# A change to a kernel

A Trainium2 kernel in Tile for eight cores. Each change is traced through the code before it is run; then its result is given, and at the end why.

## The inputs

From the reference program:

~~~python
kernel_name = 'mk_adj_resnorm_d4_adj_r2_2de0ff'
~~~

The reference program's inputs, by name, type and shape, before any split over the cores:

~~~text
x: bfloat16 [8, 1024, 128]
adj: bfloat16 [1024, 1024]
L0_gnn_W: bfloat16 [128, 128]
L0_gnn_b_lin: bfloat16 [128]
L0_gnn_b: bfloat16 [128]
L1_gnn_W1: bfloat16 [128, 256]
L1_gnn_W2: bfloat16 [256, 512]
L1_gnn_W3: bfloat16 [512, 128]
L2_gnn_W1: bfloat16 [256, 128]
L2_gnn_b1: bfloat16 [256]
L2_gnn_g1: bfloat16 [256]
L2_gnn_be1: bfloat16 [256]
L2_gnn_W2: bfloat16 [128, 256]
L2_gnn_b2: bfloat16 [128]
L2_gnn_g2: bfloat16 [128]
L2_gnn_be2: bfloat16 [128]
L3_gnn_W: bfloat16 [128, 384]
~~~

## The kernel

This version passes the check below. Lines that stand in the diff are not repeated here, as marked.

~~~python
import numpy as np
import concourse.bass as bass
import concourse.tile as tile
from concourse import mybir
BF = mybir.dt.bfloat16
F = mybir.dt.float32
U32 = mybir.dt.uint32
# ... lines 8 to 18 stand in the diff
    PSUM = bass.MemoryType.PSUM
    pid = PE.partition_id()
    def mm(o, l, r, start, stop, skip=False):
        return PE.matmul(o, l, r, start=start, stop=stop, skip_group_check=skip)
    def sl(c, w=512):
        return slice(c * w, c * w + w)
    with tc.tile_pool(name="cst", bufs=1) as cst:
        sbg = tc.tile_pool(name="sb0", bufs=1, side="right")
# ... lines 27 to 33 stand in the diff
        POOL.tensor_scalar(nident[:], ident[:], -2.0 ** 60, 0.0, ALU.mult, ALU.add)
        ones = cst.tile([128, 128], BF, name="ones")
        DVE.memset(ones[:], 1.0)
        epst = cst.tile([128, 1], F, name="epst")
        DVE.memset(epst[:], EPS)
        xn = cst.tile([128, 8, 128], BF, name="xn")
        nc.sync.dma_start(out=xn[:], in_=ins["x"][0].rearrange("(p t) c -> p t c", t=8))
        W0 = cst.tile([128, 128], BF, name="W0")
        nc.scalar.dma_start(out=W0[:], in_=ins["L0_gnn_W"][:, :])
        def col(name, key, k, eng):
# ... lines 44 to 57 stand in the diff
        nc.sync.dma_start(out=W2[:], in_=ins["L1_gnn_W2"].rearrange("(k p) h -> p k h", p=128))
        W3 = cst.tile([128, 4, 128], BF, name="W3")
        nc.sync.dma_start(out=W3[:], in_=ins["L1_gnn_W3"].rearrange("(k p) h -> p k h", p=128))
        B1 = cst.tile([128, 2, 128], BF, name="B1")
        nc.sync.dma_start(out=B1[:], in_=ins["L2_gnn_W1"].rearrange("(k p) h -> p k h", p=128))
        B2 = cst.tile([128, 256], BF, name="B2")
        nc.sync.dma_start(out=B2[:], in_=ins["L2_gnn_W2"][:, :])
        WQ = cst.tile([128, 384], BF, name="WQ")
        nc.sync.dma_start(out=WQ[:], in_=ins["L3_gnn_W"][:, :])
        g1 = col("g1", "L2_gnn_g1", 2, nc.sync)
# ... lines 68 to 96 stand in the diff
        x3 = cst.tile([128, 8, 128], BF, name="x3")
# ... lines 98 to 106 stand in the diff
            def bank2():
                return ps.tile([128, 1024], F, name="bank2", bufs=2)
            pb = bank(BF)
            for t in range(8):
                PE.transpose(pb[:, 128 * t:128 * t + 128], xn[:, t, :], ident[:])
            xT = sb.tile([128, 128, 8], BF, name="xT")
            pbv = pb[:].rearrange("c (t p) -> c p t", t=8)
            DVE.tensor_copy(xT[:, 0:64, :], pbv[:, 0:64, :])
            ACT.copy(xT[:, 64:128, :], pbv[:, 64:128, :])
            xTf = xT[:].rearrange("c p t -> c (p t)")
            hT = sb.tile([128, 1024], BF, name="hT")
            for c in range(2):
                p = bank()
                mm(p[:], W0[:], xTf[:, sl(c)], True, True)
                if c == 0:
# ... lines 122 to 300 stand in the diff
                al = sb.tile([128, 8, K * 3], F, name=f"ball{tag}")
                gather(al[:], st[:].rearrange("p k s -> p (k s)"), "bn" + tag)
                mv = sb.tile([128, K, 2], F, name=f"bmv{tag}")
                for k in range(K):
                    DVE.bn_aggr(mv[:, k, :], al[:, :, 3 * k:3 * k + 3])
                rs = sb.tile([128, K], F, name=f"brs{tag}")
# ... lines 307 to 321 stand in the diff
            DVE.tensor_tensor(tb[:], wr[:], mv[:, :, 0], ALU.subtract)
            DVE.tensor_tensor(sc[:], rs[:], g1[:], ALU.mult)
# ... lines 324 to 361 stand in the diff
                p = bank()
                for j in range(4):
# ... lines 364 to 371 stand in the diff
        sb = sbg.__enter__()
        with tc.tile_pool(name="pl3", bufs=1, space=PSUM, reuse_waits="tile") as ps:
# ... lines 374 to 412 stand in the diff
~~~

## The check

Each version is built for the chip and then run in the instruction-level simulator with its race detector on. The run must end, and the outputs must be finite and agree with the reference within bounds. A version can fail by a data race, a semaphore race, a deadlock, NaN or inf, wrong values, a read of memory that it has not written, or a refusal by the build. The simulator fills memory that was never written with NaN and refuses most reads of bytes that still belong to an earlier tile. Tile gives a tile its slot at its first write; tiles of one tag take their slots in the order in which the code first writes them, while other ready work may be reordered; a deadlock over slots is found when the kernel is built.

## Change 1, to the kernel above

~~~diff
--- before.py
+++ after.py
@@ -8,11 +8,15 @@
 AF = mybir.ActivationFunctionType
 ALU = mybir.AluOpType
 AX = mybir.AxisListType
+ET = mybir.EngineType
 EPS = 1e-5
 GROUPS = [list(range(8))]
 def input_shard_spec():
     return {"x": (("core_a", "core_b", "hbm"), None, None)}
 def kernel(tc, ins, outs):
+    with tc.manual_schedule(engines={ET.PE, ET.Activation, ET.DVE, ET.Pool, ET.SP}):
+        body(tc, ins, outs)
+def body(tc, ins, outs):
     nc = tc.nc
     out = outs[0]
     PE, ACT, DVE, POOL = nc.tensor, nc.scalar, nc.vector, nc.gpsimd
@@ -27,7 +31,7 @@
         sb = sbg.__enter__()
         ACT.preload_act_table_set("natural_log_exp_and_others")
         ident = cst.tile([128, 128], BF, name="ident")
-        POOL.memset(ident[:], 1.0)
+        DVE.memset(ident[:], 1.0)
         POOL.affine_select(out=ident[:], in_=ident[:], compare_op=ALU.is_equal, fill=0.0, base=0,
                            pattern=[[-1, 128]], channel_multiplier=1)
         nident = cst.tile([128, 128], BF, name="nident")
@@ -44,14 +48,15 @@
             t = cst.tile([128, k], BF, name=name)
             eng.dma_start(out=t[:], in_=ins[key].rearrange("(k p) -> p k", p=128))
             return t
-        blin = col("blin", "L0_gnn_b_lin", 1, nc.scalar)
         A = [cst.tile([128, 1024], BF, name=f"A{t}") for t in range(8)]
         av = ins["adj"].rearrange("(p t) m -> p t m", t=8)
-        for t in range(8):
+        nc.sync.dma_start(out=A[0][:], in_=av[:, 0, :])
+        blin = col("blin", "L0_gnn_b_lin", 1, nc.scalar)
+        for t in range(1, 8):
             nc.sync.dma_start(out=A[t][:], in_=av[:, t, :])
         brow = cst.tile([128, 2, 128], BF, name="brow")
-        POOL.dma_start(out=brow[:, 0, :], in_=ins["L0_gnn_b_lin"].rearrange("(o c) -> o c", o=1).broadcast_to([128, 128]))
-        POOL.dma_start(out=brow[:, 1, :], in_=ins["L0_gnn_b"].rearrange("(o c) -> o c", o=1).broadcast_to([128, 128]))
+        nc.sync.dma_start(out=brow[:, 0, :], in_=ins["L0_gnn_b_lin"].rearrange("(o c) -> o c", o=1).broadcast_to([128, 128]))
+        nc.sync.dma_start(out=brow[:, 1, :], in_=ins["L0_gnn_b"].rearrange("(o c) -> o c", o=1).broadcast_to([128, 128]))
         W1 = cst.tile([128, 256], BF, name="W1")
         nc.sync.dma_start(out=W1[:], in_=ins["L1_gnn_W1"][:, :])
         W2 = cst.tile([128, 2, 512], BF, name="W2")
@@ -68,29 +73,11 @@
         be1 = col("be1", "L2_gnn_be1", 2, nc.sync)
         g2 = col("g2", "L2_gnn_g2", 1, nc.sync)
         be2 = col("be2", "L2_gnn_be2", 1, nc.sync)
-        def ln(z, T, res, act=(), rest=DVE):
-            st = sb.tile([128, T, 6], F, name="ln_st", bufs=2)
-            mv = sb.tile([128, T, 2], F, name="ln_mv", bufs=2)
-            rs = sb.tile([128, T], F, name="ln_rs", bufs=2)
-            for t in range(T):
-                DVE.bn_stats(st[:, t, :], z[t])
-            for t in range(T):
-                DVE.bn_aggr(mv[:, t, :], st[:, t, :])
-            ACT.activation(rs[:], mv[:, :, 1], AF.Ln, bias=epst[:])
-            ACT.activation(rs[:], rs[:], AF.Exp, scale=-0.5)
-            if act:
-                nm = sb.tile([128, T], F, name="ln_nm", bufs=2)
-                DVE.scalar_tensor_tensor(nm[:], mv[:, :, 0], -1.0, rs[:], ALU.mult, ALU.mult)
-            for t in range(T):
-                if t in act:
-                    ACT.activation(res[t], z[t], AF.Identity, bias=nm[:, t:t + 1], scale=rs[:, t:t + 1])
-                else:
-                    rest.tensor_scalar(res[t], z[t], mv[:, t, 0:1], rs[:, t:t + 1], ALU.subtract, ALU.mult)
         ATall = cst.tile([128, 8, 1024], BF, name="ATall")
         A2all = cst.tile([128, 8, 1024], BF, name="A2all")
         AT = [ATall[:, m, :] for m in range(8)]
         A2 = [A2all[:, m, :] for m in range(8)]
-        AH = [cst.tile([128, 1024], BF, name=f"AH{t}") for t in range(8)]
+        MT = [cst.tile([128, 1024], BF, name=f"MT{t}") for t in range(8)]
         x1 = cst.tile([128, 8, 128], BF, name="x1")
         x2 = cst.tile([128, 8, 128], BF, name="x2")
         xs = cst.tile([128, 8, 128], BF, name="xs")
@@ -98,9 +85,36 @@
         qT = cst.tile([128, 1024], BF, name="qT")
         kT = cst.tile([128, 1024], BF, name="kT")
         va = cst.tile([128, 8, 4, 33], BF, name="va")
-        POOL.memset(va[:, :, :, 32:33], 1.0)
+        DVE.memset(va[:, :, :, 32:33], 1.0)
         ha = cst.tile([128, 8, 129], BF, name="ha")
-        POOL.memset(ha[:, :, 128:129], 1.0)
+        DVE.memset(ha[:, :, 128:129], 1.0)
+        def gather(dst, src, name):
+            with tc.collective(replica_groups=GROUPS, shared_outs=[dst], sems=1, stream=name) as cc:
+                (recv,) = cc.sems
+                cc.remote_dma_broadcast_einops(dst, src, remote_sem=recv, repeat="R p f -> S p R f")
+                cc.wait_inc(recv, 16, acquire=[dst])
+        class LN:
+            def __init__(self, T):
+                self.T = T
+                self.st = sb.tile([128, T, 6], F, name="ln_st", bufs=3)
+                self.mv = sb.tile([128, T, 2], F, name="ln_mv", bufs=3)
+                self.rs = sb.tile([128, T], F, name="ln_rs", bufs=3)
+                self.nm = None
+            def stats(self, t, z):
+                DVE.bn_stats(self.st[:, t, :], z)
+            def rstd(self):
+                for t in range(self.T):
+                    DVE.bn_aggr(self.mv[:, t, :], self.st[:, t, :])
+                ACT.activation(self.rs[:], self.mv[:, :, 1], AF.Ln, bias=epst[:])
+                ACT.activation(self.rs[:], self.rs[:], AF.Exp, scale=-0.5)
+            def act_bias(self):
+                self.nm = sb.tile([128, self.T], F, name="ln_nm", bufs=3)
+                DVE.scalar_tensor_tensor(self.nm[:], self.mv[:, :, 0], -1.0, self.rs[:], ALU.mult, ALU.mult)
+            def apply(self, t, z, res, eng):
+                if eng is ACT:
+                    ACT.activation(res, z, AF.Identity, bias=self.nm[:, t:t + 1], scale=self.rs[:, t:t + 1])
+                else:
+                    eng.tensor_scalar(res, z, self.mv[:, t, 0:1], self.rs[:, t:t + 1], ALU.subtract, ALU.mult)
         with tc.tile_pool(name="ps", bufs=4, space=PSUM) as ps:
             def bank(dt=F):
                 return ps.tile([128, 512 if dt == F else 1024], dt, name="bank")
@@ -122,179 +136,289 @@
                     DVE.tensor_scalar(hT[:, sl(c)], p[:], blin[:], None, ALU.add)
                 else:
                     ACT.activation(hT[:, sl(c)], p[:], AF.Identity, bias=blin[:])
-            for c in range(2):
-                p = bank()
-                for j in range(4):
-                    t = 4 * c + j
-                    mm(p[:, sl(j, 128)], xT[:, :, t], W0[:], True, True)
-                ACT.copy(ha[:, 4 * c:4 * c + 4, 0:128], p[:].rearrange("p (t c) -> p t c", c=128))
             bsum = sb.tile([128, 128], F, name="bsum")
-            POOL.tensor_tensor(bsum[:], brow[:, 0, :], brow[:, 1, :], ALU.add)
             xb = sb.tile([128, 8, 128], F, name="xb")
             z0 = sb.tile([128, 8, 128], F, name="z")
             mx = sb.tile([128, 8], F, name="mx")
             rin = sb.tile([128, 8], F, name="rin")
-            def l0_tile(t):
-                Z = sb.tile([128, 1024], BF, name="Z", bufs=3)
-                DVE.tensor_scalar(Z[:], A[t][:], 0.0, None, ALU.is_equal)
-                Ap = sb.tile([128, 1024], BF, name="Ap", bufs=3)
-                POOL.tensor_scalar(Ap[:], A[t][:], 2.0 ** -30, 1.0, ALU.add, ALU.mult)
+            Z, Ap, P, PT, o0 = {}, {}, {}, {}, {}
+            def l0_mask(t):
+                Z[t] = sb.tile([128, 1024], BF, name="Z", bufs=4)
+                DVE.tensor_scalar(Z[t][:], A[t][:], 0.0, None, ALU.is_equal)
+            def l0_scores(t, ahead=None):
                 S = bank2()
                 for c in range(2):
                     mm(S[:, sl(c)], hT[:, t::8], hT[:, sl(c)], True, False)
                 for c in range(2):
-                    mm(S[:, sl(c)], nident[:], Z[:, sl(c)], False, True)
+                    mm(S[:, sl(c)], nident[:], Z[t][:, sl(c)], False, True)
                 T = sb.tile([128, 1024], F, name="T", bufs=2)
-                DVE.tensor_tensor_reduce(T[:], S[:], Ap[:], 1.0, -3.0e38, ALU.mult, ALU.max, mx[:, t:t + 1])
+                DVE.tensor_tensor_reduce(T[:], S[:], Ap[t][:], 1.0, -3.0e38, ALU.mult, ALU.max, mx[:, t:t + 1])
+                if ahead is not None:
+                    l0_mask(ahead)
                 nm = sb.tile([128, 1], F, name="nm", bufs=2)
                 DVE.tensor_scalar(nm[:], mx[:, t:t + 1], -1.0, None, ALU.mult)
-                P = sb.tile([128, 1024], BF, name="P", bufs=2)
-                ACT.activation(P[:], T[:], AF.Exp, bias=nm[:])
+                P[t] = sb.tile([128, 1024], BF, name="P", bufs=3)
+                ACT.activation(P[t][:], T[:], AF.Exp, bias=nm[:])
+            def l0_turn(t):
                 pp = bank(BF)
                 for m in range(8):
-                    PE.transpose(pp[:, sl(m, 128)], P[:, m::8], ident[:])
-                PT = sb.tile([128, 1024], BF, name="PT", bufs=2)
-                ACT.copy(PT[:], pp[:])
-                o = bank()
+                    PE.transpose(pp[:, sl(m, 128)], P[t][:, m::8], ident[:])
+                PT[t] = sb.tile([128, 1024], BF, name="PT", bufs=3)
+                ACT.copy(PT[t][:], pp[:])
+            def l0_pv(t):
+                o0[t] = bank()
                 for m in range(8):
-                    mm(o[:, 0:129], PT[:, sl(m, 128)], ha[:, m, :], m == 0, m == 7)
+                    mm(o0[t][:, 0:129], PT[t][:, sl(m, 128)], ha[:, m, :], m == 0, m == 7)
+            lns = [LN(4), LN(2), LN(2)]
+            where = {t: (lns[0], t) if t < 4 else (lns[t // 2 - 1], t % 2) for t in range(8)}
+            def l0_out(t):
+                o = o0[t]
                 DVE.reciprocal(rin[:, t:t + 1], o[:, 128:129])
-                POOL.tensor_tensor(xb[:, t, :], xn[:, t, :], bsum[:], ALU.add)
                 DVE.scalar_tensor_tensor(z0[:, t, :], o[:, 0:128], rin[:, t:t + 1], xb[:, t, :], ALU.mult, ALU.add)
-            def gather(dst, src, name):
-                with tc.collective(replica_groups=GROUPS, shared_outs=[dst], sems=1, stream=name) as cc:
-                    (recv,) = cc.sems
-                    cc.remote_dma_broadcast_einops(dst, src, remote_sem=recv, repeat="R p f -> S p R f")
-                    cc.wait_inc(recv, 16, acquire=[dst])
-            for t in range(4):
-                l0_tile(t)
-            p = bank(BF)
+                l, j = where[t]
+                l.stats(j, z0[:, t, :])
+                if t == 3:
+                    l.rstd()
+                    for t in range(4):
+                        l.apply(t, z0[:, t, :], x1[:, t, :], POOL)
+                elif t == 5:
+                    l.rstd()
+                    for t in range(2):
+                        l.apply(t, z0[:, 4 + t, :], x1[:, 4 + t, :], POOL if t else DVE)
+                elif t == 7:
+                    l.rstd()
+                    l.act_bias()
+                    l.apply(0, z0[:, 6, :], x1[:, 6, :], DVE)
+                    l.apply(1, z0[:, 7, :], x1[:, 7, :], ACT)
             for t in range(8):
-                PE.transpose(p[:, sl(t, 128)], A[t][:, bass.ds(pid, 128, 8)], ident[:])
-            ATm = sb.tile([128, 1024], BF, name="ATm")
-            A2m = sb.tile([128, 1024], BF, name="A2m")
-            ACT.activation(A2m[:], p[:], AF.Square)
-            DVE.tensor_scalar(ATm[:].bitcast(U32), p[:].bitcast(U32), 0, None, ALU.bitwise_or)
-            gather(A2all[:], A2m[:], "a2")
-            gather(ATall[:], ATm[:], "at")
-            for t in range(4, 8):
-                l0_tile(t)
-            for c in range(2):
-                ln([z0[:, 4 * c + j, :] for j in range(4)], 4, [x1[:, 4 * c + j, :] for j in range(4)], rest=POOL if c == 0 else DVE)
+                Ap[t] = sb.tile([128, 1024], BF, name="Ap", bufs=8)
+                POOL.tensor_scalar(Ap[t][:], A[t][:], 2.0 ** -30, 1.0, ALU.add, ALU.mult)
+            for t in range(2):
+                l0_mask(t)
+            for i in range(11):
+                if i < 8:
+                    l0_scores(i, i + 2 if i < 6 else None)
+                if i == 0:
+                    for c in range(2):
+                        p = bank()
+                        for j in range(4):
+                            t = 4 * c + j
+                            mm(p[:, sl(j, 128)], xT[:, :, t], W0[:], True, True)
+                        ACT.copy(ha[:, 4 * c:4 * c + 4, 0:128], p[:].rearrange("p (t c) -> p t c", c=128))
+                if 1 <= i < 9:
+                    l0_turn(i - 1)
+                if 2 <= i < 10:
+                    l0_pv(i - 2)
+                if i >= 3:
+                    l0_out(i - 3)
+                if i == 2:
+                    p = bank(BF)
+                    for t in range(8):
+                        PE.transpose(p[:, sl(t, 128)], A[t][:, bass.ds(pid, 128, 8)], ident[:])
+                    ATm = sb.tile([128, 1024], BF, name="ATm")
+                    A2m = sb.tile([128, 1024], BF, name="A2m")
+                    ACT.activation(A2m[:], p[:], AF.Square)
+                    DVE.tensor_scalar(ATm[:].bitcast(U32), p[:].bitcast(U32), 0, None, ALU.bitwise_or)
+                    gather(A2all[:], A2m[:], "a2")
+                    gather(ATall[:], ATm[:], "at")
+                    POOL.tensor_tensor(bsum[:], brow[:, 0, :], brow[:, 1, :], ALU.add)
+                    for t in range(8):
+                        POOL.tensor_tensor(xb[:, t, :], xn[:, t, :], bsum[:], ALU.add)
+            rsum = sb.tile([128, 8], F, name="rsum")
+            csum = sb.tile([128, 8], F, name="csum")
+            dA = sb.tile([128, 8], F, name="dA")
+            dtmp = sb.tile([128, 8, 128], BF, name="dtmp")
+            junk = sb.tile([128, 1024], BF, name="junk")
+            for t in range(8):
+                POOL.tensor_tensor(dtmp[:, t, :], A[t][:, t::8], ident[:], ALU.mult)
+            def rows(ts):
+                for t in ts:
+                    DVE.reduce_sum(rsum[:, t:t + 1], A[t][:], axis=AX.X)
+            def cols(ts):
+                for t in ts:
+                    ACT.activation(junk[:], AT[t], AF.Identity, accum_out=csum[:, t:t + 1])
+            B1T = cst.tile([128, 256], BF, name="B1T")
+            B2T = cst.tile([128, 2, 128], BF, name="B2T")
             gT = sb.tile([128, 1024], BF, name="gT")
             p2 = bank2()
-            for m in range(8):
-                for c in range(2):
-                    mm(p2[:, sl(c)], x1[:, m, :], A2[m][:, sl(c)], m == 0, m == 7)
+            for m in range(6):
+                for c in range(2):
+                    mm(p2[:, sl(c)], x1[:, m, :], A2[m][:, sl(c)], m == 0, False)
+            for c in range(2):
+                for m in (6, 7):
+                    mm(p2[:, sl(c)], x1[:, m, :], A2[m][:, sl(c)], False, m == 7)
+            rows((0, 1))
+            cols((0, 1))
             ACT.copy(gT[:, sl(0)], p2[:, sl(0)])
             DVE.tensor_copy(gT[:, sl(1)], p2[:, sl(1)])
+            p = bank(BF)
+            for k in range(2):
+                PE.transpose(p[:, sl(k, 128)], B1[:, k, :], ident[:])
+                PE.transpose(p[:, sl(2 + k, 128)], B2[:, sl(k, 128)], ident[:])
             h1 = sb.tile([128, 8, 256], BF, name="h1")
             for k in range(4):
-                p = bank()
+                pk = bank()
                 for j in range(2):
                     t = 2 * k + j
-                    mm(p[:, sl(j, 256)], gT[:, sl(t, 128)], W1[:], True, True)
+                    mm(pk[:, sl(j, 256)], gT[:, sl(t, 128)], W1[:], True, True)
                 o = h1[:, 2 * k:2 * k + 2, :].rearrange("p t c -> p (t c)")
                 if k % 2 == 0:
-                    ACT.activation(o, p[:], AF.Relu)
+                    ACT.activation(o, pk[:], AF.Relu)
                 else:
-                    DVE.tensor_scalar(o, p[:], 0.0, None, ALU.max)
+                    DVE.tensor_scalar(o, pk[:], 0.0, None, ALU.max)
+                if k == 1:
+                    ACT.copy(B1T[:], p[:, 0:256])
+                    ACT.copy(B2T[:], p[:, 256:512].rearrange("p (k c) -> p k c", c=128))
             g2T = [sb.tile([128, 1024], BF, name=f"g2T{k}") for k in range(2)]
+            pg = []
             for k in range(2):
-                p2 = bank2()
-                for m in range(8):
+                pg.append(bank2())
+                for m in range(6):
                     for c in range(2):
-                        mm(p2[:, sl(c)], h1[:, m, sl(k, 128)], A2[m][:, sl(c)], m == 0, m == 7)
-                ACT.copy(g2T[k][:, sl(0)], p2[:, sl(0)])
-                DVE.tensor_copy(g2T[k][:, sl(1)], p2[:, sl(1)])
+                        mm(pg[k][:, sl(c)], h1[:, m, sl(k, 128)], A2[m][:, sl(c)], m == 0, False)
+                for c in range(2):
+                    for m in (6, 7):
+                        mm(pg[k][:, sl(c)], h1[:, m, sl(k, 128)], A2[m][:, sl(c)], False, m == 7)
+                if k == 0:
+                    rows((2, 3))
+                    cols((2, 3, 4))
+                else:
+                    rows((4, 5, 6))
+                    cols((5, 6, 7))
+                ACT.copy(g2T[k][:, sl(0)], pg[k][:, sl(0)])
+                DVE.tensor_copy(g2T[k][:, sl(1)], pg[k][:, sl(1)])
             h2T = [sb.tile([128, 1024], BF, name=f"h2T{k}") for k in range(4)]
-            for qq in range(2):
-                pq = [bank2(), bank2()]
-                for k in range(2):
-                    for q in range(2):
-                        for c in range(2):
-                            mm(pq[q][:, sl(c)], W2[:, k, sl(2 * qq + q, 128)], g2T[k][:, sl(c)], k == 0, k == 1)
-                for q in range(2):
-                    o = h2T[2 * qq + q]
-                    ACT.activation(o[:, sl(0)], pq[q][:, sl(0)], AF.Relu)
-                    DVE.tensor_scalar(o[:, sl(1)], pq[q][:, sl(1)], 0.0, None, ALU.max)
+            pq = {}
+            def w2(q, k):
+                for c in range(2):
+                    mm(pq[q][c], W2[:, k, sl(q, 128)], g2T[k][:, sl(c)], k == 0, k == 1)
+            def relu2(q):
+                ACT.activation(h2T[q][:, sl(0)], pq[q][0], AF.Relu)
+                DVE.tensor_scalar(h2T[q][:, sl(1)], pq[q][1], 0.0, None, ALU.max)
+            def halves(t):
+                return [t[:, sl(0)], t[:, sl(1)]]
+            pq[0] = halves(bank2())
+            w2(0, 0)
+            pq[1] = [bank()[:], bank()[:]]
+            w2(1, 0)
+            w2(0, 1)
+            relu2(0)
+            w2(1, 1)
+            relu2(1)
+            pq[2] = halves(bank2())
+            w2(2, 0)
+            w2(2, 1)
+            relu2(2)
+            pq[3] = [bank()[:], bank()[:]]
+            w2(3, 0)
+            w2(3, 1)
+            relu2(3)
             s3 = sb.tile([128, 8, 128], BF, name="s3")
             for c in range(2):
                 p = bank()
-                for j in range(4):
-                    t = 4 * c + j
-                    for q in range(4):
-                        mm(p[:, sl(j, 128)], h2T[q][:, sl(t, 128)], W3[:, q, :], q == 0, q == 3)
+                for q in range(4):
+                    for j in range(4):
+                        mm(p[:, sl(j, 128)], h2T[q][:, sl(4 * c + j, 128)], W3[:, q, :], q == 0 and j == 0, q == 3, skip=True)
                 (ACT.copy if c == 0 else DVE.tensor_copy)(s3[:, 4 * c:4 * c + 4, :].rearrange("p t c -> p (t c)"), p[:])
-            dA = sb.tile([128, 8], F, name="dA")
-            dtmp = sb.tile([128, 8, 128], BF, name="dtmp")
-            rsum = sb.tile([128, 8], F, name="rsum")
-            for t in range(8):
-                POOL.tensor_tensor(dtmp[:, t, :], A[t][:, t::8], ident[:], ALU.mult)
-                DVE.reduce_sum(rsum[:, t:t + 1], A[t][:], axis=AX.X)
+            pz = [bank(), bank()]
+            for c in range(2):
+                for j in range(4):
+                    mm(pz[c][:, sl(j, 128)], ident[:], x1[:, 4 * c + j, :], j == 0, False, skip=True)
+            for m in range(4):
+                for c in range(2):
+                    for j in range(4):
+                        mm(pz[c][:, sl(j, 128)], A2[m][:, sl(4 * c + j, 128)], s3[:, m, :], False, False, skip=True)
+            for c in range(2):
+                for j in range(4):
+                    for m in range(4, 8):
+                        mm(pz[c][:, sl(j, 128)], A2[m][:, sl(4 * c + j, 128)], s3[:, m, :], False, m == 7, skip=True)
+            rows((7,))
             DVE.reduce_sum(dA[:], dtmp[:], axis=AX.X)
-            pd = bank()
-            for t in range(8):
-                for s in range(8):
-                    mm(pd[:, t:t + 1], A[s][:, t::8], ones[:, 0:1], s == 0, s == 7, skip=True)
             deg = sb.tile([128, 8], F, name="deg")
-            DVE.tensor_tensor(deg[:], pd[:, 0:8], rsum[:], ALU.add)
+            DVE.tensor_tensor(deg[:], csum[:], rsum[:], ALU.add)
             DVE.scalar_tensor_tensor(deg[:], deg[:], 1.0, dA[:], ALU.add, ALU.subtract)
             dinv = cst.tile([128, 8], F, name="dinv")
             ACT.activation(dinv[:], deg[:], AF.Ln)
             ACT.activation(dinv[:], dinv[:], AF.Exp, scale=-0.5)
-            dd = sb.tile([128, 8, 128], BF, name="dd")
+            dhi = sb.tile([128, 8], BF, name="dhi")
+            dlo = sb.tile([128, 8], F, name="dlo")
+            DVE.tensor_copy(dhi[:], dinv[:])
+            DVE.tensor_tensor(dlo[:], dinv[:], dhi[:], ALU.subtract)
+            dd = sb.tile([128, 2, 1024], BF, name="dd")
             for t in range(8):
-                POOL.tensor_scalar(dd[:, t, :], ident[:], dinv[:, t:t + 1], 0.0, ALU.mult, ALU.add)
-            dB = sb.tile([128, 1024], BF, name="dB")
-            for c in range(2):
-                p = bank()
-                mm(p[:], ones[:], dd[:, 4 * c:4 * c + 4, :].rearrange("p t c -> p (t c)"), True, True)
-                ACT.copy(dB[:, sl(c)], p[:])
-            for m in range(8):
-                POOL.tensor_tensor(AH[m][:], AT[m], dB[:], ALU.mult)
-            B1T = cst.tile([128, 256], BF, name="B1T")
-            B2T = cst.tile([128, 2, 128], BF, name="B2T")
-            p = bank(BF)
-            for k in range(2):
-                PE.transpose(p[:, 128 * k:128 * k + 128], B1[:, k, :], ident[:])
-                PE.transpose(p[:, 256 + 128 * k:384 + 128 * k], B2[:, sl(k, 128)], ident[:])
-            ACT.copy(B1T[:], p[:, 0:256])
-            ACT.copy(B2T[:], p[:, 256:512].rearrange("p (k c) -> p k c", c=128))
-            for c in range(2):
-                p = bank()
+                POOL.tensor_scalar(dd[:, 0, sl(t, 128)], ident[:], dinv[:, t:t + 1], 0.0, ALU.mult, ALU.add)
+                POOL.tensor_scalar(dd[:, 1, sl(t, 128)], ident[:], dlo[:, t:t + 1], 0.0, ALU.mult, ALU.add)
+            for m in range(4):
+                DVE.tensor_scalar(MT[m][:], AT[m], 0.0, None, ALU.not_equal)
+            rd = sb.tile([128, 8], F, name="rd")
+            nmd = sb.tile([128, 8], F, name="nmd")
+            for c in range(2):
+                l = LN(4)
+                cs = slice(4 * c, 4 * c + 4)
+                for j in range(4):
+                    l.stats(j, pz[c][:, sl(j, 128)])
+                l.rstd()
+                DVE.tensor_tensor(rd[:, cs], l.rs[:], dinv[:, cs], ALU.mult)
+                DVE.scalar_tensor_tensor(nmd[:, cs], l.mv[:, :, 0], -1.0, rd[:, cs], ALU.mult, ALU.mult)
                 for j in range(4):
                     t = 4 * c + j
-                    for m in range(8):
-                        mm(p[:, sl(j, 128)], A2[m][:, sl(t, 128)], s3[:, m, :], m == 0, False)
-                    mm(p[:, sl(j, 128)], ident[:], x1[:, t, :], False, True)
-                ln([p[:, sl(j, 128)] for j in range(4)], 4, [x2[:, 4 * c + j, :] for j in range(4)], act=(3,))
-                for j in range(4):
-                    t = 4 * c + j
-                    POOL.tensor_scalar(xs[:, t, :], x2[:, t, :], dinv[:, t:t + 1], 0.0, ALU.mult, ALU.add)
+                    z = pz[c][:, sl(j, 128)]
+                    if j % 2 == 0:
+                        DVE.tensor_scalar(xs[:, t, :], z, l.mv[:, j, 0:1], rd[:, t:t + 1], ALU.subtract, ALU.mult)
+                    else:
+                        ACT.activation(xs[:, t, :], z, AF.Identity, bias=nmd[:, t:t + 1], scale=rd[:, t:t + 1])
+                for j in range(4):
+                    l.apply(j, pz[c][:, sl(j, 128)], x2[:, 4 * c + j, :], DVE)
+                if c == 0:
+                    dB = sb.tile([128, 1024], F, name="dB")
+                    for h in range(2):
+                        p = bank()
+                        for s in range(2):
+                            mm(p[:], ones[:], dd[:, s, sl(h)], s == 0, s == 1)
+                        ACT.copy(dB[:, sl(h)], p[:])
             agc = sb.tile([128, 1024], BF, name="agc")
+            af = sb.tile([128, 1024], F, name="af")
             ref = sb.tile([128, 1], F, name="ref")
+            nref = sb.tile([128, 1], F, name="nref")
             rhl = sb.tile([128, 2], BF, name="rhl")
             p2 = bank2()
-            for m in range(8):
-                for c in range(2):
-                    mm(p2[:, sl(c)], xs[:, m, :], AH[m][:, sl(c)], m == 0, False, skip=True)
-            for t in range(8):
-                mm(p2[:, sl(t, 128)], xs[:, t, :], dd[:, t, :], False, t % 4 == 3, skip=True)
-            DVE.tensor_copy(ref[:], p2[:, 0:1])
-            nref = sb.tile([128, 1], F, name="nref")
-            DVE.tensor_scalar(nref[:], ref[:], -1.0, None, ALU.mult)
-            DVE.tensor_scalar(agc[:, sl(0)], p2[:, sl(0)], ref[:], None, ALU.subtract)
-            ACT.activation(agc[:, sl(1)], p2[:, sl(1)], AF.Identity, bias=nref[:])
+            for m in range(4):
+                for c in range(2):
+                    mm(p2[:, sl(c)], xs[:, m, :], AT[m][:, sl(c)], m == 0, False, skip=True)
+            for c in range(2):
+                for m in range(4, 8):
+                    mm(p2[:, sl(c)], xs[:, m, :], AT[m][:, sl(c)], False, False, skip=True)
+                for j in range(4):
+                    mm(p2[:, sl(4 * c + j, 128)], xs[:, 4 * c + j, :], ident[:], False, j == 3, skip=True)
+            DVE.tensor_tensor(ref[:], p2[:, 0:1], dB[:, 0:1], ALU.mult)
+            for c in range(2):
+                DVE.tensor_tensor(af[:, sl(c)], p2[:, sl(c)], dB[:, sl(c)], ALU.mult)
+                if c == 0:
+                    DVE.tensor_scalar(nref[:], ref[:], -1.0, None, ALU.mult)
+                    ACT.activation(agc[:, sl(c)], af[:, sl(c)], AF.Identity, bias=nref[:])
+                else:
+                    DVE.tensor_scalar(agc[:, sl(c)], af[:, sl(c)], ref[:], None, ALU.subtract)
             DVE.tensor_copy(rhl[:, 0:1], ref[:])
             DVE.tensor_tensor(rhl[:, 1:2], ref[:], rhl[:, 0:1], ALU.subtract)
+            hp = [bank2(), None]
+            hp[1] = bank2()
+            for c in range(2):
+                for k in range(2):
+                    mm(hp[k][:, sl(c)], B1T[:, sl(k, 128)], agc[:, sl(c)], True, True)
+            pw = bank()
+            for k in range(2):
+                mm(pw[:, 2 * k:2 * k + 2], B1T[:, sl(k, 128)], rhl[:], True, True)
+            wr = sb.tile([128, 2], F, name="wr")
             def batch_stats(tiles, K, tag, shift=None):
                 st = sb.tile([128, K, 3], F, name=f"bst{tag}")
                 DVE.memset(st[:, :, 0:1], 1.0)
                 raw = sb.tile([128, K, 2, 6], F, name=f"braw{tag}")
+                for c in range(2):
+                    for k in range(K):
+                        DVE.bn_stats(raw[:, k, c, :], tiles[k][:, sl(c)])
+                if shift is not None:
+                    DVE.reduce_sum(shift[:], pw[:, 0:4].rearrange("p (k s) -> p k s", s=2), axis=AX.X)
                 for k in range(K):
-                    for c in range(2):
-                        DVE.bn_stats(raw[:, k, c, :], tiles[k][:, sl(c)])
                     DVE.bn_aggr(st[:, k, 1:3], raw[:, k, :, :].rearrange("p c s -> p (c s)"))
                 if shift is not None:
                     DVE.tensor_tensor(st[:, :, 1], st[:, :, 1], shift[:], ALU.add)
@@ -307,15 +431,6 @@
                 ACT.activation(rs[:], mv[:, :, 1], AF.Ln, bias=epst[:])
                 ACT.activation(rs[:], rs[:], AF.Exp, scale=-0.5)
                 return mv, rs
-            hp = [bank2(), bank2()]
-            for k in range(2):
-                for c in range(2):
-                    mm(hp[k][:, sl(c)], B1T[:, sl(k, 128)], agc[:, sl(c)], True, True)
-            pw = bank()
-            for k in range(2):
-                mm(pw[:, 2 * k:2 * k + 2], B1T[:, sl(k, 128)], rhl[:], True, True)
-            wr = sb.tile([128, 2], F, name="wr")
-            DVE.reduce_sum(wr[:], pw[:, 0:4].rearrange("p (k s) -> p k s", s=2), axis=AX.X)
             mv, rs = batch_stats(hp, 2, "a", wr)
             sc = sb.tile([128, 2], F, name="sc")
             tb = sb.tile([128, 2], F, name="tb")
@@ -324,38 +439,50 @@
             DVE.tensor_tensor(tb[:], tb[:], sc[:], ALU.mult)
             DVE.tensor_tensor(tb[:], be1[:], tb[:], ALU.add)
             hh = [sb.tile([128, 1024], BF, name=f"hh{k}") for k in range(2)]
+            op = ps.tile([128, 1024], F, name="bank2", bufs=2) if False else [bank(), bank()]
             for c in range(2):
                 ACT.activation(hh[0][:, sl(c)], hp[0][:, sl(c)], AF.Relu, bias=tb[:, 0:1], scale=sc[:, 0:1])
                 DVE.tensor_scalar(hh[1][:, sl(c)], hp[1][:, sl(c)], sc[:, 1:2], tb[:, 1:2], ALU.mult, ALU.add)
                 DVE.tensor_scalar(hh[1][:, sl(c)], hh[1][:, sl(c)], 0.0, None, ALU.max)
-            op = [bank2()]
-            for c in range(2):
                 for k in range(2):
-                    mm(op[0][:, sl(c)], B2T[:, k, :], hh[k][:, sl(c)], k == 0, k == 1)
-            mv2, rs2 = batch_stats(op, 1, "b")
+                    mm(op[c][:], B2T[:, k, :], hh[k][:, sl(c)], k == 0, k == 1)
+            class Two:
+                def __getitem__(self, key):
+                    return op[key[1].start // 512][:]
+            mv2, rs2 = batch_stats([Two()], 1, "b")
             sc2 = sb.tile([128, 1], F, name="sc2")
             tb2 = sb.tile([128, 1], F, name="tb2")
             DVE.tensor_tensor(sc2[:], rs2[:], g2[:], ALU.mult)
             DVE.tensor_tensor(tb2[:], mv2[:, 0, 0:1], sc2[:], ALU.mult)
             DVE.tensor_tensor(tb2[:], be2[:], tb2[:], ALU.subtract)
             yT = sb.tile([128, 1024], BF, name="yT")
-            ACT.activation(yT[:, sl(0)], op[0][:, sl(0)], AF.Identity, bias=tb2[:], scale=sc2[:])
-            DVE.tensor_scalar(yT[:, sl(1)], op[0][:, sl(1)], sc2[:], tb2[:], ALU.mult, ALU.add)
             x3T = sb.tile([128, 1024], BF, name="x3T")
-            for c in range(2):
-                p = bank()
+            ACT.activation(yT[:, sl(0)], op[0][:], AF.Identity, bias=tb2[:], scale=sc2[:])
+            DVE.tensor_scalar(yT[:, sl(1)], op[1][:], sc2[:], tb2[:], ALU.mult, ALU.add)
+            pz = []
+            for c in range(2):
+                pz.append(bank())
                 for j in range(4):
                     t = 4 * c + j
-                    mm(p[:, sl(j, 128)], yT[:, sl(t, 128)], ident[:], True, False)
-                    mm(p[:, sl(j, 128)], ident[:], x2[:, t, :], False, True)
-                ln([p[:, sl(j, 128)] for j in range(4)], 4, [x3[:, 4 * c + j, :] for j in range(4)], act=(3,))
+                    mm(pz[c][:, sl(j, 128)], ident[:], x2[:, t, :], j == 0, False, skip=True)
+                for j in range(4):
+                    t = 4 * c + j
+                    mm(pz[c][:, sl(j, 128)], yT[:, sl(t, 128)], ident[:], False, True, skip=True)
+            for c in range(2):
+                l = LN(4)
+                for j in range(4):
+                    l.stats(j, pz[c][:, sl(j, 128)])
+                l.rstd()
+                l.act_bias()
+                for j in range(4):
+                    l.apply(j, pz[c][:, sl(j, 128)], x3[:, 4 * c + j, :], ACT if j % 2 else DVE)
                 p = bank(BF)
                 for j in range(4):
                     PE.transpose(p[:, sl(j, 128)], x3[:, 4 * c + j, :], ident[:])
                 ACT.copy(x3T[:, sl(c)], p[:, 0:512])
                 p = bank()
                 mm(p[:], WQ[:, 128:256], x3T[:, sl(c)], True, True)
-                ACT.copy(kT[:, sl(c)], p[:])
+                (ACT.copy if c == 0 else DVE.tensor_copy)(kT[:, sl(c)], p[:])
                 p = bank()
                 mm(p[:], WQ[:, 0:128], x3T[:, sl(c)], True, True)
                 DVE.tensor_copy(qT[:, sl(c)], p[:])
@@ -364,8 +491,7 @@
                     t = 4 * c + j
                     mm(p[:, sl(j, 128)], x3T[:, sl(t, 128)], WQ[:, 256:384], True, True)
                 DVE.tensor_copy(va[:, 4 * c:4 * c + 4, :, 0:32], p[:].rearrange("p (t h d) -> p t h d", t=4, h=4))
-            MT = [cst.tile([128, 1024], BF, name=f"MT{t}") for t in range(8)]
-            for m in range(8):
+            for m in range(4, 8):
                 DVE.tensor_scalar(MT[m][:], AT[m], 0.0, None, ALU.not_equal)
         sbg.__exit__(None, None, None)
         sbg = tc.tile_pool(name="sb2", bufs=1, side="right", reuse_waits="tile")
@@ -374,39 +500,72 @@
             SCALE = float(1.0 / np.sqrt(32.0))
             ov = out.rearrange("b (p t) c -> p b t c", t=8)
             fin = cst.tile([128, 8, 128], BF, name="fin")
+            units = []
             for t0, nt in ((0, 4), (4, 2), (6, 2)):
+                mp = 4 // nt
+                for hp2 in range(2):
+                    for m0 in range(0, 8, mp):
+                        units.append((t0, nt, mp, hp2, m0))
+            Pt, acs, z3s = {}, {}, {}
+            def first(u):
+                t0, nt, mp, hp2, m0 = u
                 w = 128 * nt
                 cols = slice(128 * t0, 128 * t0 + w)
-                mp = 512 // w
-                z3 = sb.tile([128, nt, 128], F, name=f"z3_{t0}")
-                for hp2 in range(2):
-                    ac = ps.tile([128, 4, 2, 33], F, name="ac", bufs=2)
-                    for m0 in range(0, 8, mp):
-                        S = ps.tile([128, 2, mp, w], F, name="S", bufs=3)
-                        for i in range(mp):
-                            for h in range(2):
-                                r = 32 * (2 * hp2 + h)
-                                mm(S[:, h, i, :], kT[r:r + 32, sl(m0 + i, 128)], qT[r:r + 32, cols], True, True)
-                        E = sb.tile([128, 2, mp, w], BF, name="E3", bufs=4)
-                        ACT.activation(E[:], S[:], AF.Exp, scale=SCALE)
-                        P = sb.tile([128, 2, mp, w], BF, name="P3", bufs=4)
-                        for i in range(mp):
-                            for h in range(2):
-                                DVE.tensor_tensor(P[:, h, i, :], E[:, h, i, :], MT[m0 + i][:, cols], ALU.mult)
-                            for j in range(nt):
-                                for h in range(2):
-                                    m = m0 + i
-                                    mm(ac[:, j, h, :], P[:, h, i, sl(j, 128)], va[:, m, 2 * hp2 + h, :],
-                                       m == 0 and j == 0 and h == 0, m == 7, skip=True)
-                    ri = sb.tile([128, 4, 2], F, name="ri", bufs=2)
-                    DVE.reciprocal(ri[:, 0:nt], ac[:, 0:nt, :, 32])
-                    zv = z3[:].rearrange("p t (h d) -> p t h d", h=4)
+                S = ps.tile([128, 2, mp, w], F, name="S", bufs=3)
+                for i in range(mp):
                     for h in range(2):
-                        DVE.tensor_tensor(zv[:, :, 2 * hp2 + h, :], ac[:, 0:nt, h, 0:32], ri[:, 0:nt, h:h + 1].broadcast_to([128, nt, 32]), ALU.mult)
-                POOL.tensor_tensor(z3[:], z3[:], x3[:, t0:t0 + nt, :], ALU.add)
-                ln([z3[:, j, :] for j in range(nt)], nt, [fin[:, t0 + j, :] for j in range(nt)])
-                ev = cst.tile([128, 8, w], BF, name=f"ev{t0}")
+                        r = 32 * (2 * hp2 + h)
+                        mm(S[:, h, i, :], kT[r:r + 32, sl(m0 + i, 128)], qT[r:r + 32, cols], True, True)
+                E = sb.tile([128, 2, mp, w], BF, name="E3", bufs=4)
+                ACT.activation(E[:], S[:], AF.Exp, scale=SCALE)
+                P = Pt[u] = sb.tile([128, 2, mp, w], BF, name="P3", bufs=4)
+                for i in range(mp):
+                    for h in range(2):
+                        DVE.tensor_tensor(P[:, h, i, :], E[:, h, i, :], MT[m0 + i][:, cols], ALU.mult)
+            def second(u):
+                t0, nt, mp, hp2, m0 = u
+                P = Pt[u]
+                if m0 == 0:
+                    acs[t0, hp2] = ps.tile([128, 4, 2, 33], F, name="ac", bufs=2)
+                    if hp2 == 0:
+                        z3s[t0] = sb.tile([128, nt, 128], F, name=f"z3_{t0}")
+                ac = acs[t0, hp2]
+                for i in range(mp):
+                    for j in range(nt):
+                        for h in range(2):
+                            m = m0 + i
+                            mm(ac[:, j, h, :], P[:, h, i, sl(j, 128)], va[:, m, 2 * hp2 + h, :],
+                               m == 0 and j == 0 and h == 0, m == 7, skip=True)
+            def third(u):
+                t0, nt, mp, hp2, m0 = u
+                if m0 + mp < 8:
+                    return
+                ac = acs[t0, hp2]
+                z3 = z3s[t0]
+                ri = sb.tile([128, 4, 2], F, name="ri", bufs=2)
+                DVE.reciprocal(ri[:, 0:nt], ac[:, 0:nt, :, 32])
+                zv = z3[:].rearrange("p t (h d) -> p t h d", h=4)
+                for h in range(2):
+                    DVE.tensor_tensor(zv[:, :, 2 * hp2 + h, :], ac[:, 0:nt, h, 0:32], ri[:, 0:nt, h:h + 1].broadcast_to([128, nt, 32]), ALU.mult)
+                if hp2 == 0:
+                    return
+                (DVE if t0 == 6 else POOL).tensor_tensor(z3[:], z3[:], x3[:, t0:t0 + nt, :], ALU.add)
+                l = LN(nt)
+                for j in range(nt):
+                    l.stats(j, z3[:, j, :])
+                l.rstd()
+                for j in range(nt):
+                    l.apply(j, z3[:, j, :], fin[:, t0 + j, :], DVE)
+                ev = cst.tile([128, 8, 128 * nt], BF, name=f"ev{t0}")
                 gather(ev[:], fin[:, t0:t0 + nt, :].rearrange("p t c -> p (t c)"), f"o{t0}")
                 for b in range(0, 8, 4):
                     nc.sync.dma_start(out=ov[:, b:b + 4, t0:t0 + nt, :], in_=ev[:, b:b + 4, :].rearrange("p b (t c) -> p b t c", t=nt))
+            n = len(units)
+            for i in range(n + 3):
+                if i < n:
+                    first(units[i])
+                if 2 <= i < n + 2:
+                    second(units[i - 2])
+                if i >= 3:
+                    third(units[i - 3])
         sbg.__exit__(None, None, None)
~~~

### Trace

1. Hunks in order.
- A wrapper sets program order on PE, ACT, DVE, Pool and SP; the `ident`, `va` and `ha` memsets go to DVE; the `brow` loads go to SP; `blin` moves behind `A[0]`.
- `ln` becomes class `LN` (tags `ln_st`, `ln_mv`, `ln_rs`, `ln_nm`, 3 slots). `AH` goes and `MT` moves up.
- L0 becomes an 11-trip pipeline: `Z` 4, `Ap` 8, `P` and `PT` 3 slots, tag `bank` (4 banks), `bank2` (2 x 2 banks).
- L1 gets new matmul orders, `cols` with `accum_out`, and shared banks `pz`.
- L2 uses raw `AT`, with the scale `dB` applied afterwards from `dd`, and `Two` over `op`.
- L3 holds two `pz` banks. Attention is pipelined with lags 2 and 3.

2. First inputs. `DVE.memset(ident)` precedes `affine_select` on Pool, and `nident` follows on Pool; Tile sees these writes under the tile's name. `brow` keeps its DRAM source and a 128-row destination. This is a plain copy, and the Trainium skill's DMA page lets SP issue those and lets a source repeat. Closed.

3. Does the L0 pipeline jam on `bank`? By trip: 0 writes two `ha` banks; 1 writes pp0; 2 writes pp1, o0 and the adjacency `p`; 3 writes pp2 and o1, then `l0_out(0)` reads o0; 4 writes pp3 and o2, then reads o1. pp3 can take o0's slot, whose DVE readers were issued in trip 3. Trips 9 and 10 only drain. `P[3]` needs `P[0]`, transposed in trip 1. `S` of trip 2 needs `S[0]`, read by the reduce of trip 0. `Z[4]` needs `Z[0]`, read by PE in trip 0. No reader of a needed slot lies behind its waiter.

4. Who writes `xb` before `l0_out(0)`? Pool does in trip 2, after both gathers, and DVE reads it in trip 3. A receive on Pool would delay it, but the sends take their data only from trip 2's `A2m` and `ATm`, built from `A` and PE, so their data form no circle. `Ap[0..7]` stands earlier on Pool and needs only `A`.

5. `l0_out` rebinds `t` inside a branch: it was used for `where[t]` before, and `elif` is not re-entered. `lns[0]` has T=4, the others T=2, with j = t % 2. `act_bias` precedes the one ACT apply. The fourth `LN` needs `lns[0]` released by Pool applies that wait for nothing later. Closed.

6. Is `csum` the removed column sum? ATm at (i, 128t+q) is adj[8q+t, 8i+pid], so the row sum of `AT[m]` at partition i is the column sum of node 8i+m. The old `pd[:, t]` held the same quantity. `accum_out` is fp32, and the skill's ScalarE table page describes the accumulator as the sum along the free dim. Each `csum` column is written once, and all eight are covered by (0,1), (2,3,4), (5,6,7). `rows` covers 0 to 7 as well.

7. Shared banks. In `s3`, `start` holds only at q=0, j=0. That matmul has 128 output partitions, so it clears bits in all quadrants of the bank; j=1..3 then find clear bits and overwrite, and q=1..3 add. The Trainium skill's PSUM page allows one first matmul per bank with disjoint columns. `pz` in L1 and L3 and `p2` in L2 follow this form. `p2` spans two banks and starts at m=0 in both.

8. L1 slots: the `p` of the transposes is read by ACT at k=1, before `pk` of k=3. `pg[1]` needs `p2`, copied before. `pq[0]` needs `pg[0]`'s copies, and `pq[2]` needs `pg[1]`'s. All of these were issued earlier.

9. L2 values: dd(p, t, q) is ident times `dinv`, rounded to bf16, plus the residue `dlo`; the ones matmul gives `dinv` per column. xs times AT plus xs through `ident`, then times `dB`, equals the old sum with `AH` and diagonal `dd`. nmd = -mean*rd matches the DVE form. `af` has one PSUM input and one in SBUF, which is legal. `hp[1]` needs `p2` free, whose last readers are the `af` products; these need no `hp`. `wr` is now summed inside `batch_stats` before its add, so it is written before `tb` reads it. `Two` maps start 0 and 512 to `op[0]` and `op[1]`.

10. L3 slots, the tightest place. `pz[0]` and `pz[1]` are live; trip c=0 then writes the bf16 `p`, then kT, qT and va banks. Two slots stay free at first. qT can use a slot whose ACT reader has been issued, or `pz[0]`'s after its applies. For va: would it have to take `pz[1]`'s slot, whose DVE stats come in c=1, behind va's own DVE copy? A strict rotation would make that a cycle. Slots are taken from a free pool, however, and by then the bf16 bank (`x3T` copy) and the kT bank (ACT copy) both have issued readers. So va has another slot, and the suspicion closes on that rule.

11. Attention: 16+8+8 = 32 units and 35 trips. `P3` of unit 4 needs `second(0)`, issued in trip 2. `S` of unit 3 needs unit 0's Exp. `ac` of a third block needs the first block's `third`, issued earlier: unit 16's `second` is trip 18, and unit 7's `third` is trip 10. `S` is two banks x 3, plus two `ac` banks: eight. The h halves lie one bank apart, so the two row tiles of one unit do not share a bank. `LN` reads the rebound `sb`. `MT` 4..7 is written before.

12. Space. `cst`: weights, `A` and small tiles about 25.3 KB, three blocks of 16384, x, q, k, va, ha, B1T and B2T 17488, together about 92 KB. `fin` and `ev` add 18432, first written after `sb0` closes. `sb0`: through `PT` about 58 KB, rest about 53 KB, in all about 110.7 KB. The peak while `sb0` is open is about 203 KB against about 212,800 bytes. If `ev` were reserved throughout, the sum would be about 221 KB, over the limit. The right-side pool and the first-write rule speak for the smaller figure, but this stays open.

13. Weighing: orders, values and first writes close. The riskiest new access is the va bank in L3, closed by the issued `x3T` copy that frees a slot. Remaining doubts are that slot choice and the space total. The forecast is a pass with moderate confidence.

Verdict before the run: it passes the check (chance of passing: 66 in 100).

### Result

The version was refused by the build.

~~~text
ValueError: Not enough space for pool "sb0" with 108.3125 kb per partition, max_allocated=0 in MemoryType.SB. There was 99.78125 kb per partition left
Pool allocated at kernel.py:41
~~~

## Trying a fix

The message gives `sb0` a need of 108.3125 KB, which is 110912 bytes, against 99.78125 KB left, which is 102176. Hence about 110,700 of about 212,800 bytes were already taken, close to the roughly 92 KB and 18432 bytes of `fin` and `ev` that step 12 counts: those tiles are reserved throughout, the reading it left open. Counted with 32-byte padding, the printed `sb0` tiles give exactly 110912. Change 1 sets off the overflow chiefly with `Ap` at `bufs=8`, more `Z`, `P` and `PT` slots, `junk`, the fp32 `dB` and the new `af`. A repair must free 8736 bytes and keep the pipeline. `dB` and `af` match `T`, whose last reader is trip 7's Exp; `agc` matches `gT`, dead after the `W1` matmuls. Sharing saves 10240 and leaves the collectives' `ev` alone.

~~~diff
--- before.py
+++ after.py
@@ -371,5 +371,5 @@
                     l.apply(j, pz[c][:, sl(j, 128)], x2[:, 4 * c + j, :], DVE)
                 if c == 0:
-                    dB = sb.tile([128, 1024], F, name="dB")
+                    dB = sb.tile([128, 1024], F, name="T", bufs=2)
                     for h in range(2):
                         p = bank()
@@ -377,6 +377,6 @@
                             mm(p[:], ones[:], dd[:, s, sl(h)], s == 0, s == 1)
                         ACT.copy(dB[:, sl(h)], p[:])
-            agc = sb.tile([128, 1024], BF, name="agc")
-            af = sb.tile([128, 1024], F, name="af")
+            agc = sb.tile([128, 1024], BF, name="gT")
+            af = sb.tile([128, 1024], F, name="T", bufs=2)
             ref = sb.tile([128, 1], F, name="ref")
             nref = sb.tile([128, 1], F, name="nref")
~~~

`sb0` falls to 100672 bytes, 1504 below what was left. `dB` and `af` are live together and fill the two `T` slots; every reader of the old tiles was issued earlier on its engine, so the new waits close no circle. The remaining risk is a second fault that the space error hid, above all the choice of `bank` slots for the va product in L3, or the new values. A pass is more likely than not. Chance of passing: 80 in 100.

The patched version passed the check.

The run confirms that sharing `T` and `gT` makes both pools fit and that the new waits cause no deadlock; the patched version was not run on a chip. It does not test either sharing alone, but `T` by itself frees only 8192 bytes, too little. This cures the fault and keeps all of the change. `dB`, `af` and `agc` give up slots of their own, so they wait for the spent tiles' readers. No other place needs mending.

## Why change 1 failed

The deciding rule is borne out by the byte count together with the passing run: a pool takes the total of its tags in one piece, and `cst`, open around `sb0`, is charged for every tile that it will ever hold. The printed tiles of `cst`, padded in the same way, give 110656 bytes. The earlier version fitted because `sb0`'s large tiles were 26624 bytes smaller, against the 16384 bytes that `AH` then took in `cst`.

On a chip. The build refuses this version, so no program exists and nothing reaches a chip.

The trace in hindsight. Step 12 went wrong. It had the deciding sum: "If `ev` were reserved throughout, the sum would be about 221 KB, over the limit." It then preferred about 203 KB because `fin` and `ev` are "first written after `sb0` closes". The first-write rule says when a tile gets its slot inside a pool; that it also shrinks the pool's reservation was assumed. All four tiles come from `cst`, opened before `sb0` and still open after it.

Step 3 has a small error: "Trips 9 and 10 only drain". Trip 9 still runs `l0_pv(7)`, which writes a new bank. Step 10's doubt about the va bank was not borne out: the patched version keeps those lines and passed.

To carry over. When a change adds slots or tiles to one pool while another stays open, add both pools in bytes over all their tags, counting tiles of the outer pool first written after the inner one closes. The first-write rule for slots should not be used to shrink a pool's reservation.
